# A change to a kernel

A Trainium2 kernel in Tile for eight cores. Each change is traced through the code before it is run; then its result is given, and at the end why.

## The inputs

From the reference program:

~~~python
kernel_name = 'mk_macaron_d1_jaxref_r8_ca2da3'
_drawn_inputs = setup_float32
def setup_float32(seed: int=0):
    np.random.seed(seed)
    _w = jnp.asarray
    def _L0_attn_setup():
        import jax, jax.numpy as jnp
        import numpy as np
        HEADS = 16
        def _split_heads(t, h):
            b, y, hd = t.shape
            d = hd // h
            return t.reshape(b, y, h, d).transpose(0, 2, 1, 3).reshape(b * h, y, d)
        def _merge_heads(t, b, h):
            bh, y, d = t.shape
            return t.reshape(b, h, y, d).transpose(0, 2, 1, 3).reshape(b, y, h * d)
        key = jax.random.key(0)
        ks = jax.random.split(key, 5)
        B, S, D = (8, 512, 128)
        scale = 1.0 / np.sqrt(D)
        x = jax.random.normal(ks[0], (B, S, D), dtype=jnp.float32)
        Wq = jax.random.normal(ks[1], (D, D), dtype=jnp.float32) * scale
        Wk = jax.random.normal(ks[2], (D, D), dtype=jnp.float32) * scale
        Wv = jax.random.normal(ks[3], (D, D), dtype=jnp.float32) * scale
        Wo = jax.random.normal(ks[4], (D, D), dtype=jnp.float32) * scale
        return {'x': x, 'Wq': Wq, 'Wk': Wk, 'Wv': Wv, 'Wo': Wo}
    _L0_attn_in = _L0_attn_setup()
    def _L0_ffn_setup():
        import jax, jax.numpy as jnp
        import numpy as np
        B, S, DIM = (4, 256, 128)
        E, K, HID = (8, 2, 512)
        key = jax.random.key(0)
        ks = jax.random.split(key, 8)
        init = lambda k, sh: jax.random.normal(k, sh, jnp.float32) * 0.02
        return {'x': jax.random.normal(ks[0], (B, S, DIM), jnp.float32), 'gate_w': init(ks[1], (DIM, E)), 'gate_b': jnp.zeros((E,), jnp.float32), 'w1': init(ks[2], (E, DIM, HID)), 'b1': jnp.zeros((E, HID), jnp.float32), 'w2': init(ks[3], (E, HID, DIM)), 'b2': jnp.zeros((E, DIM), jnp.float32), 'ws1': init(ks[4], (DIM, HID)), 'bs1': jnp.zeros((HID,), jnp.float32), 'ws2': init(ks[5], (HID, DIM)), 'bs2': jnp.zeros((DIM,), jnp.float32)}
    _L0_ffn_in = _L0_ffn_setup()
    _d = {'L0_attn_x': _L0_attn_in['x'], 'L0_attn_Wq': _L0_attn_in['Wq'], 'L0_attn_Wk': _L0_attn_in['Wk'], 'L0_attn_Wv': _L0_attn_in['Wv'], 'L0_attn_Wo': _L0_attn_in['Wo'], 'L0_ffn_gate_w': _L0_ffn_in['gate_w'], 'L0_ffn_gate_b': _L0_ffn_in['gate_b'], 'L0_ffn_w1': _L0_ffn_in['w1'], 'L0_ffn_b1': _L0_ffn_in['b1'], 'L0_ffn_w2': _L0_ffn_in['w2'], 'L0_ffn_b2': _L0_ffn_in['b2'], 'L0_ffn_ws1': _L0_ffn_in['ws1'], 'L0_ffn_bs1': _L0_ffn_in['bs1'], 'L0_ffn_ws2': _L0_ffn_in['ws2'], 'L0_ffn_bs2': _L0_ffn_in['bs2']}
    _x0 = _d['L0_attn_x']
    _d['L0_attn_x'] = jax.random.normal(jax.random.fold_in(jax.random.key(0), 1), (32, 256, 128), dtype=_x0.dtype)
    del _x0
    return _d
def setup_float32(seed=0):
    import zlib
    import numpy as np
    out = dict(_drawn_inputs(seed))
    spreads = {'L0_ffn_gate_b': (0.0, 0.1),
     'L0_ffn_b1': (0.0, 0.416),
     'L0_ffn_b2': (0.0, 0.1),
     'L0_ffn_bs1': (0.0, 0.317),
     'L0_ffn_bs2': (0.0, 0.1)}
    factors = {}
    for name, (base, spread) in spreads.items():
        noise = np.random.default_rng([zlib.crc32(name.encode()), seed]).standard_normal(out[name].shape)
        drawn = base * np.exp(spread * noise) if base else spread * noise
        out[name] = jnp.asarray(drawn.astype(out[name].dtype))
    for name, factor in factors.items():
        out[name] = (out[name] * factor).astype(out[name].dtype)
    return out
def setup_inputs():
    return {k: jnp.asarray(v).astype(jnp.bfloat16) for k, v in setup_float32(0).items()}
~~~

## The kernel

This version passes the check below. Lines that stand in the diff are not repeated here, as marked.

~~~python
import numpy as np
import ml_dtypes
from concourse import mybir
F32 = mybir.dt.float32
B16 = mybir.dt.bfloat16
U16 = mybir.dt.uint16
U32 = mybir.dt.uint32
A = mybir.AluOpType
ACTF = mybir.ActivationFunctionType
AX = mybir.AxisListType
ET = mybir.EngineType
EPS = 1e-5
NU = 4
def input_shard_spec():
    return {"L0_attn_x": (("core_a", "core_b", "hbm"), None, None)}
def _consts():
    p = np.arange(128)
    R = np.zeros((128, 32))
    R[p, (127 - p) // 4] = 16.0 ** ((127 - p) % 4)
    iota = np.repeat(np.arange(8)[None, :], 128, 0)
    cen = np.eye(128)
    cen[127, :] = -1.0
# ... lines 23 to 50 stand in the diff
        for k in r:
            if k in self.avail:
                o["ext"] = max(o["ext"], self.avail[k])
            if k in self.writer:
                o["deps"].add(self.writer[k])
            assert k in self.avail or k in self.writer, k
        for k in w:
            o["deps"].update(self.readers.get(k, ()))
            if k in self.writer:
                o["deps"].add(self.writer[k])
        for k in r:
            self.readers.setdefault(k, []).append(o["i"])
        for k in w:
            self.writer[k] = o["i"]
            self.readers[k] = []
        o["deps"].discard(o["i"])
# ... lines 67 to 73 stand in the diff
            for d in o["deps"]:
                succ[d].append(o["i"])
        pend_rel = {}
        for o in ops:
            for k in o["rel"]:
                pend_rel[k] = pend_rel.get(k, 0) + 1
# ... lines 80 to 86 stand in the diff
                for cls, key in o["acq"]:
# ... lines 88 to 113 stand in the diff
            done[i] = (f, eng, o["lat"])
            for k in o["rel"]:
                rel_t[k] = max(rel_t.get(k, (0.0, eng)), (f, eng))
                pend_rel[k] -= 1
# ... lines 118 to 123 stand in the diff
                    ready.add(j)
        assert len(done) == len(ops)
        return max(f for f, _, _ in done.values())
def kernel(tc, ins, outs):
    nc = tc.nc
    x_in = ins["L0_attn_x"]
# ... lines 130 to 137 stand in the diff
        def T(name, shape, dt=B16):
# ... lines 139 to 154 stand in the diff
            DT[0] += cost
# ... lines 156 to 169 stand in the diff
        dma(gb[:], g["gate_b"][:].unsqueeze(0), key="gb")
        W1 = [T(f"W1{h}", [128, 4, 512]) for h in "AB"]
        def ld_w1(h):
            for j in range(4):
                e0, d0 = (j % 2) * 4, 64 * h + (j // 2) * 32
                nr = 31 if h == 1 and j >= 2 else 32
# ... lines 176 to 189 stand in the diff
        def ld_w2(j):
            e0, js = (j % 2) * 4, j // 2
            dma(W2[32 * j:32 * j + 32],
                g["w2"][e0:e0 + 4, js * 256:js * 256 + 256, :].rearrange("e (g m) d -> g e m d", m=8),
                cost=0.8, key="W2")
        b2s = T("b2s", [9, 128])
        dma(b2s[0:8], g["b2"][:, :], key="b2s")
        dma(b2s[8:9], g["bs2"][:].unsqueeze(0), key="b2s")
        ld_w2(0)
        ld_w2(1)
        ld_x(2)
        ld_w2(2)
        ld_w2(3)
        ld_x(3)
# ... lines 204 to 209 stand in the diff
        cen = c16[:, 168:296]
        e127 = c16[0:1, 296:424]
        c32 = c16[:, 424:490].bitcast(F32)
# ... lines 213 to 220 stand in the diff
        XT = per("XT", [128, 256])
        CB = per("CB", [128, 2, 64])
        ghl = T("ghl", [128, 2, 8])
        R127 = T("R127", [128, 8, 512])
        ws1 = T("ws1", [128, 512])
        wT = T("wT", [128, 3, 128])
        BB = T("BB", [128, 2, 128])
# ... lines 228 to 234 stand in the diff
            if e == "A":
# ... lines 236 to 241 stand in the diff
            V.memset(XT[0][96:128], 1.0)
            V.memset(XA[0][64:128], 0.0)
# ... lines 244 to 269 stand in the diff
            PE.matmul(o, e127, gb[:], start=False, stop=True)
        pl.op([("PE", 0.1, 0)], pgate, r=["c16", "gt", "gb"], w=["pgd"], acq=("ms", "pgd"), prio=-20)
        pl.op([("V", 0.07, 0)], lambda e, P: V.tensor_copy(ghl[:, 0, :], P["pgd"][:, 0:8]), r=["pgd"], w=["ghi"], prio=-20)
        pl.op([("V", 0.07, 0)], lambda e, P: V.tensor_tensor(ghl[:, 1, :], P["pgd"][:, 0:8], ghl[:, 0, :], op=A.subtract),
              r=["pgd", "ghi"], w=["ghl"], rel=["pgd"], prio=-20)
        for q in (4, 5, 6, 7, 0, 1, 2, 3):
            pl.op([("PE", 0.43, 0)], lambda e, P, q=q: PE.matmul(P[f"pr{q}"], sel[:, q, :], w127[:], start=True, stop=True),
                  r=["sel", "w127"], w=[f"pr{q}"], acq=("mm", f"pr{q}"), prio=-10)
            pl.op([("A", 0.48, 0), ("V", 0.6, 0.15)], lambda e, P, q=q: copy(e, R127[:, q, :], P[f"pr{q}"]),
# ... lines 279 to 292 stand in the diff
        bbsel = T("bbsel", [9, 192])
# ... lines 294 to 302 stand in the diff
                PE.transpose(P["pwt"].bitcast(B16)[:, i * 128:(i + 1) * 128], wqkvo[:, i, :], ident)
        pl.op([("PE", 0.25, 0)], pwt, r=["wqkvo", "c16"], w=["pwt"], acq=("ms", "pwt"), prio=5)
        pl.op([("A", 0.37, 0)], lambda e, P: ACT.copy(wT[:].rearrange("p b d -> p (b d)"), P["pwt"].bitcast(B16)[:, 0:384]),
              r=["pwt"], w=["wT"], rel=["pwt"], prio=5)
        def layernorm(n, xt, xk, pr):
            st, mv = T("st" + n, [128, 2, 6], F32), T("mv" + n, [128, 2, 2], F32)
            ve, rs, xn = T("ve" + n, [128, 2], F32), T("rs" + n, [128, 2], F32), T("xn" + n, [128, 2, 128])
            for b in range(2):
                pl.op([("V", 0.2, 0)], lambda e, P, b=b: V.bn_stats(st[:, b, :], xt[:, b, :]), r=[xk[b]], w=[f"st{n}{b}"], prio=pr)
            for b in range(2):
                pl.op([("V", 0.075, 0)], lambda e, P, b=b: V.bn_aggr(mv[:, b, :], st[:, b, :]), r=[f"st{n}{b}"], w=[f"mv{n}{b}"], prio=pr)
            pl.op([("V", 0.07, 0)], lambda e, P: V.tensor_scalar(ve[:], mv[:, :, 1], EPS, None, op0=A.add),
                  r=[f"mv{n}0", f"mv{n}1"], w=["ve" + n], prio=pr)
            pl.op([("G", 0.66, 0)], lambda e, P: G_.tensor_tensor(rs[:], ve[:], nhalf[:], op=A.pow),
                  r=["ve" + n, "setup"], w=["rs" + n], prio=pr)
            for b in range(2):
                pl.op([("V", 0.24, 0)], lambda e, P, b=b: V.tensor_scalar(xn[:, b, :], xt[:, b, :], mv[:, b, 0:1], rs[:, b:b + 1],
                                                                         op0=A.subtract, op1=A.mult),
                      r=[xk[b], f"mv{n}{b}", "rs" + n], w=[f"xn{n}{b}"], prio=pr)
            return xn
        def transp(n, xn, pr):
            def f(e, P):
                o = P["pT" + n].bitcast(B16)
                for b in range(2):
                    PE.transpose(o[:, b * 128:(b + 1) * 128], xn[:, b, :], ident)
            pl.op([("PE", 0.16, 0)], f, r=[f"xn{n}0", f"xn{n}1", "c16"], w=["pT" + n], acq=("ms", "pT" + n), prio=pr)
        def prep(n, u, xt, xk, pr):
# ... lines 330 to 336 stand in the diff
            def gate(e, P):
                for b in range(2):
                    for i in range(2):
                        PE.matmul(P["pg" + n][:, b * 8:b * 8 + 8], xT[:, b * 128:(b + 1) * 128], ghl[:, i, :],
                                  start=(i == 0), stop=(i == 1))
            pl.op([("PE", 0.1, 0)], gate, r=[f"xT{u}", "ghl"], w=["pg" + n], acq=("ms", "pg" + n), prio=pr)
            mx, ix = T("mx" + n, [128, 2, 8], F32), T("ix" + n, [128, 2, 8], U32)
            rt, tags = T("rt" + n, [128, 2, 2, 32]), T("tags" + n, [128, 3, 2, 32], U16)
            hs = T("hs" + n, [128, 4, 256])
            def fmax(e, P):
                for b in range(2):
                    V.max(mx[:, b, :], P["pg" + n][:, b * 8:b * 8 + 8])
            def fidx(e, P):
                for b in range(2):
                    V.max_index(ix[:, b, :], mx[:, b, :], P["pg" + n][:, b * 8:b * 8 + 8])
            pl.op([("V", 0.15, 0)], fmax, r=["pg" + n], w=["mx" + n], prio=pr)
            pl.op([("V", 0.16, 0)], fidx, r=["pg" + n, "mx" + n], w=["ix" + n], rel=["pg" + n], prio=pr)
            ixv = ix[:, :, 0:2].rearrange("p b k -> p k b")
            pl.op([("V", 0.2, 0)], lambda e, P: V.tensor_tensor(
                rt[:], Rm.unsqueeze(1).unsqueeze(1).to_broadcast([128, 2, 2, 32]),
                ixv.unsqueeze(3).to_broadcast([128, 2, 2, 32]), op=A.mult), r=["ix" + n, "c16"], w=["rt" + n], prio=pr)
            def tagmm(e, P):
                o = P["pt" + n]
                r2 = rt[:].rearrange("p k b n -> p (k b n)")
                PE.matmul(o[:, 0:128], ones[:, 0, :], r2, start=True, stop=True)
                PE.matmul(o[:, 128:192], ones[:, 1, :], r2[:, 0:64], start=True, stop=False)
# ... lines 363 to 369 stand in the diff
            pl.op([("V", 0.07, 0)], lambda e, P: V.tensor_tensor(d[:], mx[:, :, 0], mx[:, :, 1], op=A.subtract),
                  r=["mx" + n], w=["d" + n], prio=pr + 1)
            pl.op([("A", 0.1, 0)], lambda e, P: ACT.activation(th[:], d[:], ACTF.Tanh, scale=0.5), r=["d" + n], w=["th" + n], prio=pr)
            def fcw(e, P):
                V.tensor_scalar(cw[:, 0, :], th[:], 0.5, 0.5, op0=A.mult, op1=A.add)
                V.tensor_scalar(cw[:, 1, :], th[:], -0.5, 0.5, op0=A.mult, op1=A.add)
            pl.op([("V", 0.14, 0)], fcw, r=["th" + n], w=["cw" + n], prio=pr + 1)
            pl.op([("V", 0.1, 0)], lambda e, P: V.tensor_tensor(
                oh[:], iota8.unsqueeze(1).unsqueeze(1).to_broadcast([128, 2, 2, 8]),
                ixv.unsqueeze(3).to_broadcast([128, 2, 2, 8]), op=A.is_equal), r=["ix" + n, "c16"], w=["oh" + n], prio=pr + 2)
            pl.op([("G", 0.2, 0)], lambda e, P: G_.tensor_tensor(
                ohc[:], oh[:], cw[:].unsqueeze(3).to_broadcast([128, 2, 2, 8]), op=A.mult),
                r=["oh" + n, "cw" + n], w=["ohc" + n], prio=pr + 2)
            pl.op([("G", 0.18, 0)], lambda e, P: G_.tensor_tensor(CB[u][:, :, 0:8], ohc[:, 0], ohc[:, 1], op=A.add),
                  r=["ohc" + n, f"CBi{u}"], w=[f"CB{u}"], prio=pr + 2)
            pl.op([("PE", 0.08, 0)], lambda e, P: PE.transpose(
                P["pc" + n].bitcast(B16)[:, 0:128], CB[u][:].rearrange("p b n -> p (b n)"), ident),
                r=[f"CB{u}", "c16"], w=["pc" + n], acq=("ms", "pc" + n), prio=pr + 2)
            pl.op([("V", 0.13, 0), ("A", 0.2, 0.05)], lambda e, P: copy(e, cT[:], P["pc" + n].bitcast(B16)[:, 0:128]),
                  r=["pc" + n], w=["cT" + n], rel=["pc" + n], prio=pr + 2)
            for c in range(2):
                def sh(e, P, c=c):
                    for i in range(2):
                        PE.matmul(P[f"sh{n}{c}"][:, i * 256:(i + 1) * 256], ws1[:, (2 * c + i) * 128:(2 * c + i + 1) * 128], xT[:],
                                  start=True, stop=True)
                pl.op([("PE", 0.27, 0)], sh, r=[f"xT{u}", "ws1"], w=[f"sh{n}{c}"], acq=("mm", f"sh{n}{c}"), prio=pr + 3)
                pl.op([("A", 0.48, 0)], lambda e, P, c=c: ACT.activation(
                    hs[:, 2 * c:2 * c + 2, :], P[f"sh{n}{c}"].rearrange("p (c t) -> p c t", c=2), ACTF.Gelu),
                    r=[f"sh{n}{c}"], w=[f"hs{n}{c}"], rel=[f"sh{n}{c}"], prio=pr + 3)
            return dict(tags=tags, cw=cw, cT=cT, hs=hs)
        def ffn(n, u, b, D, xt, xk, xo, ok, pr):
            nb = f"{n}{b}"
# ... lines 402 to 413 stand in the diff
                def sc(e, P, k=k):
                    if e == "V":
# ... lines 416 to 432 stand in the diff
            for i in range(2):
                def m2(e, P, i=i):
# ... lines 435 to 447 stand in the diff
            xn = layernorm(n, x1[u], x1k, pr)
            Gb, Ab, Pb, Rb, Mb, xT = (T(t + n, [128, 128]) for t in ("Gb", "Ab", "Pb", "Rb", "Mb", "xTd"))
            xT = T("xTa" + n, [128, 256])
            zm, zc, mz = T("zm" + n, [128, 16, 8], F32), T("zc" + n, [128, 8], F32), T("mz" + n, [128, 1], F32)
            t, den, rd, ez = (T(s + n, [128, 8], F32) for s in ("tz", "den", "rd", "ez"))
            sz, rz = T("sz" + n, [128, 1], F32), T("rz" + n, [128, 1], F32)
            def pe(key, r, f, dur=0.09):
                pl.op([("PE", dur, 0)], f, r=r, w=[key + n], acq=("ms", key + n), prio=pr)
            def ev_(key, dst, wkey):
                pl.op([("V", 0.2, 0), ("A", 0.2, 0.06)], lambda e, P: copy(e, dst[:], P[key + n][:, 0:128]),
                      r=[key + n], w=[wkey + n], rel=[key + n], prio=pr)
            def fG(e, P):
                for s in range(2):
                    PE.matmul(P["pG" + n][:, 0:128], xn[:, s, :], xn[:, s, :], start=(s == 0), stop=(s == 1))
            pe("pG", [f"xn{n}0", f"xn{n}1"], fG, 0.16)
            ev_("pG", Gb, "Gb")
            pe("pA", ["Gb" + n, "wT"], lambda e, P: PE.matmul(P["pA" + n][:, 0:128], Gb[:], wT[:, 0, :], start=True, stop=True))
            ev_("pA", Ab, "Ab")
            pe("pZ", ["Ab" + n, "wT"], lambda e, P: PE.matmul(P["pZ" + n][:, 0:128], wT[:, 1, :], Ab[:], start=True, stop=True))
            pl.op([("V", 0.2, 0)], lambda e, P: V.tensor_tensor(
                zm[:], P["pZ" + n][:, 0:128].rearrange("p (a j) -> p a j", a=16),
                maskS.unsqueeze(2).to_broadcast([128, 16, 8]), op=A.mult), r=["pZ" + n, "c16"], w=["zm" + n], rel=["pZ" + n], prio=pr)
            transp(n, xn, pr + 0.5)
            pl.op([("A", 0.26, 0.0), ("V", 0.2, 0.1)], lambda e, P: copy(e, xT[:], P["pT" + n].bitcast(B16)[:, 0:256]),
                  r=["pT" + n], w=["xTa" + n], rel=["pT" + n], prio=pr + 0.5)
            pl.op([("V", 0.2, 0)], lambda e, P: V.tensor_reduce(zc[:], zm[:].rearrange("p a j -> p j a"), axis=AX.X, op=A.add),
                  r=["zm" + n], w=["zc" + n], prio=pr)
            pl.op([("V", 0.08, 0)], lambda e, P: V.tensor_reduce(mz[:], zc[:], axis=AX.X, op=A.max, negate=True),
                  r=["zc" + n], w=["mz" + n], prio=pr)
            pl.op([("A", 0.19, 0)], lambda e, P: ACT.activation(t[:], zc[:], ACTF.Tanh, bias=mz[:]), r=["zc" + n, "mz" + n], w=["tz" + n], prio=pr)
            pl.op([("V", 0.07, 0)], lambda e, P: V.tensor_scalar(den[:], t[:], -1.0, 1.0, op0=A.mult, op1=A.add),
                  r=["tz" + n], w=["den" + n], prio=pr)
            pl.op([("V", 0.12, 0)], lambda e, P: V.reciprocal(rd[:], den[:]), r=["den" + n], w=["rd" + n], prio=pr)
            pl.op([("V", 0.08, 0)], lambda e, P: V.tensor_scalar(ez[:], rd[:], -0.5, None, op0=A.add, op1=A.add, accum_out=sz[:]),
                  r=["rd" + n], w=["ez" + n], prio=pr)
            pl.op([("V", 0.075, 0)], lambda e, P: V.reciprocal(rz[:], sz[:]), r=["ez" + n], w=["rz" + n], prio=pr)
            pl.op([("V", 0.2, 0)], lambda e, P: V.scalar_tensor_tensor(
                Pb[:].rearrange("p (a j) -> p a j", a=16), ez[:].unsqueeze(1).to_broadcast([128, 16, 8]), rz[:],
                mask1.unsqueeze(2).to_broadcast([128, 16, 8]), op0=A.mult, op1=A.mult),
                r=["ez" + n, "rz" + n, "c16"], w=["Pb" + n], prio=pr)
            pe("pR", ["Pb" + n, "wqkvo"], lambda e, P: PE.matmul(P["pR" + n][:, 0:128], Pb[:], wqkvo[:, 3, :], start=True, stop=True))
            ev_("pR", Rb, "Rb")
            pe("pM", ["Rb" + n, "wT"], lambda e, P: PE.matmul(P["pM" + n][:, 0:128], Rb[:], wT[:, 2, :], start=True, stop=True))
            ev_("pM", Mb, "Mb")
            def fO(e, P):
                for b in range(2):
                    PE.matmul(P["pO" + n][:, b * 128:(b + 1) * 128], xT[:, b * 128:(b + 1) * 128], Mb[:], start=True, stop=True)
            pe("pO", ["xTa" + n, "Mb" + n], fO, 0.16)
            for b in range(2):
                pl.op([("V", 0.2, 0)], lambda e, P, b=b: V.tensor_tensor(
# ... lines 498 to 518 stand in the diff
            xk = [f"x{u}", f"x{u}"]
            x1k, x2k, x3k = ([f"x{i}{u}0", f"x{i}{u}1"] for i in (1, 2, 3))
            DD[u] = prep(f"f{u}", u, xs[u], xk, DU * u - 8 if u else -30)
            for b in range(2):
                ffn(f"f{u}", u, b, DD[u], xs[u], xk, x1[u], x1k, DU * (u + b / 2))
        for u in range(NU):
            x1k, x2k, x3k = ([f"x{i}{u}0", f"x{i}{u}1"] for i in (1, 2, 3))
            attn(f"a{u}", u, DU * u + 4)
# ... lines 527 to 534 stand in the diff
~~~

## The check

Each version is built for the chip and then run in the instruction-level simulator with its race detector on. The run must end, and the outputs must be finite and agree with the reference within bounds. A version can fail by a data race, a semaphore race, a deadlock, NaN or inf, wrong values, a read of memory that it has not written, or a refusal by the build. The simulator fills memory that was never written with NaN and refuses most reads of bytes that still belong to an earlier tile. Tile gives a tile its slot at its first write; tiles of one tag take their slots in the order in which the code first writes them, while other ready work may be reordered; a deadlock over slots is found when the kernel is built. The race detector takes semaphore waits and drains, with what follows from them, as order. Queue order serves between TensorE's matmuls and transposes, except in the row-tile case below; on another engine it does not order a compute instruction's write after an earlier compute instruction's read, whatever the distance. It also counts as data races, when nothing orders them, two engines on one PSUM bank and 32-partition quadrant, reads included; two matmuls from different row tiles of one tiling mode into one bank and quadrant; and two Pool instructions in which different Q7 cores both read or both write the same 16 partitions, the cores being counted from each operand's start partition. A wait on an engine's compute instruction covers its earlier compute instructions. Most reads of SBUF or PSUM bytes last written under another tensor's name are refused, padding included.

## Change 1, to the kernel above

~~~diff
--- before.py
+++ after.py
@@ -23,28 +23,31 @@
     cen[127, 127] = 0.0
     e127 = np.zeros((128, 128))
     e127[0, 127] = 1.0
-    k = p[:, None]
-    sel = [(k == 4 * ((p[None, :] // 32) % 2) + q) * 1.0 for q in range(4)]
-    sel += [s * ((p[None, :] != 95) & (p[None, :] != 127)) for s in sel]
-    sel = np.concatenate(sel, 1)[:8].astype(ml_dtypes.bfloat16)
     mask = (p[:, None] // 8 == np.arange(16)[None, :]) * (0.5 / np.sqrt(8.0))
     mask1 = (p[:, None] // 8 == np.arange(16)[None, :]) * 1.0
     off = (((p // 32) % 2) * 8 * 0x1111)[:, None]
     c32 = np.concatenate([off, mask, mask1], 1).astype(np.float32)
     c16 = np.concatenate([np.eye(128), R, iota, cen, e127], 1).astype(ml_dtypes.bfloat16)
     c16 = np.concatenate([c16, c32.view(np.uint16).view(ml_dtypes.bfloat16)], 1)
+    k = p[:8, None]
+    sel = [(k == 4 * ((p[None, :] // 32) % 2) + q) * 1.0 for q in range(4)]
+    sel += [s * ((p[None, :] != 95) & (p[None, :] != 127)) for s in sel]
+    sel = np.concatenate(sel, 1).astype(ml_dtypes.bfloat16)
     return c16, sel
 class Planner:
     XHOP = 0.19
     SHOP = 0.06
+    LOOK = 0.0
     def __init__(self):
+        self.busy = {}
         self.ops, self.writer, self.readers, self.avail, self.slots = [], {}, {}, {}, {}
     def hop(self, a, b):
         return self.XHOP if a != b else 0.0 if a == "PE" else self.SHOP
     def ext(self, key, t):
         self.avail[key] = t
-    def pool(self, cls, aps):
-        self.slots[cls] = [[0.0, "PE", ap] for ap in aps]
+    def banks(self, aps, caps):
+        self.bank = [[0.0, "PE", ap] for ap in aps]
+        self.slots = {cls: [[0.0, "PE", None] for _ in range(n)] for cls, n in caps.items()}
     def op(self, alts, fn, r=(), w=(), acq=None, rel=(), prio=0.0, lat=0.0):
         acq = () if acq is None else [acq] if isinstance(acq, tuple) else acq
         o = dict(i=len(self.ops), alts=alts, fn=fn, acq=acq, rel=rel, prio=prio, lat=lat, deps=set(), ext=0.0)
@@ -67,7 +70,7 @@
         self.ops.append(o)
     def run(self):
         ops = self.ops
-        free, done, held = {}, {}, {}
+        free, done, held, toks = dict(self.busy), {}, {}, {}
         left = [len(o["deps"]) for o in ops]
         succ = [[] for _ in ops]
         for o in ops:
@@ -80,7 +83,7 @@
         rel_t = {}
         ready = {o["i"] for o in ops if not left[o["i"]]}
         while ready:
-            best = None
+            cands = []
             for i in ready:
                 o = ops[i]
                 got = []
@@ -88,26 +91,37 @@
                     cand = [s for s in self.slots[cls] if s[0] is not None]
                     if not cand:
                         break
-                    got.append((key, min(cand, key=lambda s: s[0])))
+                    tok = min(cand, key=lambda s: s[0])
+                    cand = [s for s in self.bank if s[0] is not None]
+                    if not cand:
+                        break
+                    got.append((key, min(cand, key=lambda s: s[0]), tok))
                 if len(got) < len(o["acq"]):
                     continue
+                base = o["ext"]
+                for _, s, k in got:
+                    base = max(base, k[0])
+                best = None
                 for eng, dur, pen in o["alts"]:
-                    t = max(free.get(eng, 0.0), o["ext"])
-                    for _, s in got:
+                    t = max(free.get(eng, 0.0), base)
+                    for _, s, _k in got:
                         t = max(t, s[0] + self.hop(s[1], eng))
                     for d in o["deps"]:
                         f, e, l = done[d]
                         t = max(t, f + l + self.hop(e, eng))
-                    key2 = (t + pen, o["prio"], i)
-                    if best is None or key2 < best[0]:
-                        best = (key2, i, eng, dur, t, got)
-            assert best is not None, "no op can be placed"
-            _, i, eng, dur, t, got = best
+                    if best is None or t + pen < best[0]:
+                        best = (t + pen, t, eng, dur)
+                cands.append((best[1], o["prio"], i, best[2], best[3], got))
+            assert cands, "no op can be placed"
+            first = min(cands)
+            _, _, i, eng, dur, got = min((c for c in cands if c[3] == first[3] and c[0] <= first[0] + self.LOOK), key=lambda c: (c[1], c[0], c[2]))
+            t = next(c[0] for c in cands if c[2] == i)
             o = ops[i]
             ready.discard(i)
-            for k, s in got:
+            for k, s, tok in got:
                 held[k] = s
-                s[0] = None
+                toks[k] = tok
+                s[0] = tok[0] = None
             o["fn"](eng, {k: s[2] for k, s in held.items()})
             f = t + dur
             free[eng] = f
@@ -118,6 +132,7 @@
                 if not pend_rel[k]:
                     s = held.pop(k)
                     s[0], s[1] = rel_t[k]
+                    toks.pop(k)[0] = s[0]
             for j in succ[i]:
                 left[j] -= 1
                 if not left[j]:
@@ -130,8 +145,8 @@
     out = outs[0]
     g = {k.replace("L0_ffn_", "").replace("L0_attn_", ""): v for k, v in ins.items()}
     c16_np, sel_np = _consts()
+    sel_d = nc.inline_tensor(sel_np, name="sel")
     c16_d = nc.inline_tensor(c16_np, name="c16")
-    sel_d = nc.inline_tensor(sel_np, name="sel")
     V, G_, ACT, PE, SP = nc.vector, nc.gpsimd, nc.scalar, nc.tensor, nc.sync
     pl = Planner()
     with tc.sbuf_pool(name="cst", bufs=1) as C, tc.psum_pool(name="ps", bufs=1) as PS:
@@ -139,16 +154,11 @@
             return C.tile(shape, dt, name=name)
         def per(name, shape, dt=B16, n=NU):
             return [T(f"{name}{i}", shape, dt) for i in range(n)]
-        mmb = [PS.tile([128, 512], F32, name=f"mm{i}") for i in range(4)]
-        htb = [PS.tile([128, 8, 128], B16, name=f"ht{i}") for i in range(1)]
-        msb = [PS.tile([128, 2, 256], F32, name=f"msb{i}") for i in range(2)]
-        acb = PS.tile([128, 4, 128], F32, name="accs")
-        pl.pool("mm", [t[:] for t in mmb])
-        pl.pool("ht", [t[:] for t in htb])
-        pl.pool("ms", [msb[i // 2][:, i % 2, :] for i in range(4)])
-        pl.pool("accg", [None])
-        pl.pool("acc", [acb[:, i, :] for i in range(4)])
+        bk = [PS.tile([128, 512], F32, name=f"bk{i}") for i in range(8)]
+        pl.banks([t[:] for t in bk], dict(mm=4, ht=2, ms=3, acc=2))
         xs = per("x", [128, 2, 128])
+        loads = tc.manual_schedule(engines={ET.SP})
+        loads.__enter__()
         DT = [1.5]
         def dma(dst, src, cost=0.37, key=None):
             SP.dma_start(dst, src)
@@ -156,14 +166,19 @@
             if key:
                 pl.ext(key, DT[0] + 0.3)
         def ld_x(u):
-            dma(xs[u][:], x_in[u].rearrange("(p s) d -> p s d", s=2), key=f"x{u}")
+            pat = "(p s) d -> p s d" if u < NU - 1 else "(s p) d -> p s d"
+            dma(xs[u][:], x_in[u].rearrange(pat, s=2), key=f"x{u}")
         ld_x(0)
-        w127 = T("w127", [8, 512])
-        dma(w127[:], g["w1"][:, 127, :], key="w127")
-        sel = T("sels", [8, 8, 128])
-        dma(sel[:], sel_d[:].rearrange("k (q p) -> k q p", q=8), key="sel")
+        w127 = T("w127", [128, 512])
+        sel = T("sels", [128, 8, 128])
+        ones = T("ones", [128, 3, 128])
+        V.memset(ones[:, 0], 1.0)
+        V.memset(w127[:], 0.0)
+        V.memset(sel[:], 0.0)
         c16 = T("c16s", list(c16_np.shape))
         dma(c16[:], c16_d[:], key="c16")
+        dma(w127[0:8], g["w1"][:, 127, :], key="w127")
+        dma(sel[0:8], sel_d[:].rearrange("k (q p) -> k q p", q=8), key="sel")
         gt = T("gt", [128, 8])
         dma(gt[:], g["gate_w"][:, :], key="gt")
         gb = T("gb", [1, 8])
@@ -176,14 +191,13 @@
                 dma(W1[h][32 * j:32 * j + nr], g["w1"][e0:e0 + 4, d0:d0 + nr, :].rearrange("e g n -> g e n"),
                     cost=0.4, key=f"W1{h}")
         ld_w1(1)
-        dma(W1[1][95:96], g["b1"][0:4, :].unsqueeze(0), key="W11")
-        dma(W1[1][127:128], g["b1"][4:8, :].unsqueeze(0), key="W11")
+        dma(W1[1][95:128:32], g["b1"][:, :].rearrange("(e q) n -> e q n", e=2), key="W11")
         ld_w1(0)
+        ld_x(1)
         ws1r = T("ws1r", [128, 512])
         dma(ws1r[:], g["ws1"][:, :], key="ws1r")
         bs1 = T("bs1", [1, 512])
         dma(bs1[:], g["bs1"][:].unsqueeze(0), key="bs1")
-        ld_x(1)
         ws2 = T("ws2", [128, 4, 128])
         dma(ws2[:], g["ws2"][:, :].rearrange("(c p) d -> p c d", c=4), key="ws2")
         W2 = T("W2", [128, 4, 8, 128])
@@ -204,6 +218,7 @@
         wqkvo = T("wqkvo", [128, 4, 128])
         for i, nme in enumerate(["Wq", "Wk", "Wo", "Wv"]):
             dma(wqkvo[:, i, :], g[nme][:, :], key="wqkvo")
+        loads.__exit__(None, None, None)
         ident = c16[:, 0:128]
         Rm = c16[:, 128:160]
         iota8 = c16[:, 160:168]
@@ -213,8 +228,10 @@
         off = c32[:, 0:1]
         maskS = c32[:, 1:17]
         mask1 = c32[:, 17:33]
-        ones = T("ones", [128, 3, 128])
         nhalf = T("nhalf", [128, 2], F32)
+        pl.ext("ones0", 0.3)
+        pl.busy["V"] = 1.1
+        pl.busy["SP"] = 12.5
         wrm = T("wrm", [128, 2])
         XA = per("XA", [128, 256])
         XB = per("XB", [128, 256])
@@ -228,7 +245,7 @@
         x1 = per("x1_", [128, 2, 128], F32)
         x2 = per("x2_", [128, 2, 128], F32)
         x3 = per("x3_", [128, 2, 128])
-        ev = per("ev", [128, 8, 256])
+        ev = per("ev", [128, 8, 256], n=NU - 1) + per("evh", [64, 8, 256], n=2)
         def eng(e):
             return {"V": V, "G": G_, "A": ACT}[e]
         def copy(e, o, i):
@@ -236,6 +253,7 @@
                 ACT.copy(o, i)
             else:
                 eng(e).tensor_copy(o, i)
+        pl.busy["G"] = 1.65
         def setup(e, P):
             V.memset(wrm[:], 0.0)
             V.memset(nhalf[:], -0.5)
@@ -244,26 +262,28 @@
             V.memset(XB[0][0:64], 0.0)
             V.memset(CB[0][:], 0.0)
             V.memset(CB[0][:, :, 8:9], 1.0)
-            V.memset(ones[:, 0:2], 1.0)
+            V.memset(ones[:, 1, 0:64], 1.0)
             V.memset(ones[:, 1, 64:128], 0.0)
             V.memset(ones[:, 2, 0:64], 0.0)
             V.memset(ones[:, 2, 64:128], 1.0)
-        pl.op([("V", 0.9, 0)], setup, w=["setup", "XTi0", "XAi0", "XBi0", "CBi0"], prio=-99)
+        pl.op([("V", 1.0, 0)], setup, w=["setup", "XTi0", "XAi0", "XBi0", "CBi0"], prio=-99)
         def warm(e, P):
             ACT.activation(wrm[:, 1:2], wrm[:, 0:1], ACTF.Gelu)
         pl.op([("A", 1.5, 0)], warm, r=["setup"], prio=-99)
         for u in range(1, NU):
-            def setu(e, P, u=u):
-                G_.memset(XT[u][96:128], 1.0)
-                G_.memset(XA[u][64:128], 0.0)
-                G_.memset(XB[u][0:64], 0.0)
-                G_.memset(CB[u][:], 0.0)
-                G_.memset(CB[u][:, :, 8:9], 1.0)
-            pl.op([("G", 0.9, 0)], setu, w=[f"XTi{u}", f"XAi{u}", f"XBi{u}", f"CBi{u}"], prio=-50 if u < 3 else -2)
-        for i in range(64):
-            pl.op([("PE", 0.108, 0)], lambda e, P, i=i: PE.matmul(
-                P[f"fl{i}"].bitcast(F32).rearrange("p a b -> p (a b)")[:, 0:128], ones[:, 0, :], ones[:, 0, :], start=True, stop=True),
-                r=["setup"], acq=("ht", f"fl{i}"), rel=[f"fl{i}"], prio=1000)
+            alts = [("V", 0.16, 0.02), ("G", 0.26, 0)]
+            pl.ext(f"late{u}", (0.0, 0.0, 9.0, 12.0)[u])
+            pl.op(alts, lambda e, P, u=u: eng(e).memset(XT[u][96:128], 1.0), r=[f"late{u}"], w=[f"XTi{u}"], prio=u - 3)
+            pl.op(alts, lambda e, P, u=u: eng(e).memset(XA[u][64:128], 0.0), r=[f"late{u}"], w=[f"XAi{u}"], prio=u - 3)
+            pl.op(alts, lambda e, P, u=u: eng(e).memset(XB[u][0:64], 0.0), r=[f"late{u}"], w=[f"XBi{u}"], prio=u - 3)
+            def setcb(e, P, u=u):
+                eng(e).memset(CB[u][:], 0.0)
+                eng(e).memset(CB[u][:, :, 8:9], 1.0)
+            pl.op([("V", 0.2, 0.02), ("G", 0.4, 0)], setcb, r=[f"late{u}"], w=[f"CBi{u}"], prio=u - 3)
+        for i in range(100):
+            pl.op([("PE", 0.108 if i < 36 else 0.06, 0)], lambda e, P, i=i: PE.matmul(
+                P[f"fl{i}"][:, 0:128], ones[:, 0, :], ones[:, 0, :], start=True, stop=True),
+                r=["ones0"], acq=("ht", f"fl{i}"), rel=[f"fl{i}"], prio=1000 + i)
         def pgate(e, P):
             o = P["pgd"][:, 0:8]
             PE.matmul(o, cen, gt[:], start=True, stop=False)
@@ -279,14 +299,14 @@
                   r=[f"pr{q}"], w=[f"R{q}"], rel=[f"pr{q}"], prio=-10)
         for h in (1, 0):
             for q in range(4):
-                pl.op([("V", 0.335, 0), ("G", 1.1, 0.3)],
+                pl.op([("V", 0.335, 0), ("G", 1.1, 0.2)],
                       lambda e, P, q=q, h=h: eng(e).tensor_tensor(W1[h][:, q], W1[h][:, q], R127[:, 4 * h + q], op=A.subtract),
                       r=[f"W1{h}", f"R{4 * h + q}"], w=[f"W1{h}{q}"], prio=-8 - h)
         def pws(e, P):
             PE.matmul(P["pws"], cen, ws1r[:], start=True, stop=False)
             PE.matmul(P["pws"], e127, bs1[:], start=False, stop=True)
-        pl.op([("PE", 0.7, 0)], pws, r=["c16", "ws1r", "bs1"], w=["pws"], acq=("mm", "pws"), prio=-7)
-        pl.op([("A", 0.48, 0)], lambda e, P: ACT.copy(ws1[:], P["pws"]), r=["pws"], w=["ws1"], rel=["pws"], prio=-7)
+        pl.op([("PE", 0.7, 0)], pws, r=["c16", "ws1r", "bs1"], w=["pws"], acq=("mm", "pws"), prio=1)
+        pl.op([("A", 0.48, 0)], lambda e, P: ACT.copy(ws1[:], P["pws"]), r=["pws"], w=["ws1"], rel=["pws"], prio=1)
         def pbb(e, P):
             for b in range(2):
                 PE.matmul(P["pbb"][:, b * 128:(b + 1) * 128], bbsel[0:9, 64 - 64 * b:192 - 64 * b], b2s[:], start=True, stop=True)
@@ -294,9 +314,9 @@
         def mkbb(e, P):
             G_.memset(bbsel[:], 0.0)
             G_.tensor_copy(bbsel[:, 64:73], c16[0:9, 0:9])
-        pl.op([("G", 0.3, 0)], mkbb, r=["c16"], w=["bbsel"], prio=2)
+        pl.op([("G", 0.3, 0)], mkbb, r=["c16", "late2"], w=["bbsel"], prio=2)
         pl.op([("PE", 0.2, 0)], pbb, r=["bbsel", "b2s"], w=["pbb"], acq=("ms", "pbb"), prio=0)
-        pl.op([("A", 0.27, 0)], lambda e, P: ACT.copy(BB[:].rearrange("p b d -> p (b d)"), P["pbb"]),
+        pl.op([("A", 0.27, 0)], lambda e, P: ACT.copy(BB[:].rearrange("p b d -> p (b d)"), P["pbb"][:, 0:256]),
               r=["pbb"], w=["BB"], rel=["pbb"], prio=0)
         def pwt(e, P):
             for i in range(3):
@@ -330,7 +350,7 @@
             xn = layernorm(n, xt, xk, pr)
             transp(n, xn, pr)
             xT, xa, xb = XT[u], XA[u], XB[u]
-            pl.op([("V", 0.2, 0)], lambda e, P: V.tensor_copy(xT[0:127], P["pT" + n].bitcast(B16)[0:127, 0:256]),
+            pl.op([("V", 0.2, 0), ("A", 0.27, 0.1)], lambda e, P: copy(e, xT[0:127], P["pT" + n].bitcast(B16)[0:127, 0:256]),
                   r=["pT" + n, f"XTi{u}"], w=[f"xT{u}"], rel=["pT" + n], prio=pr)
             pl.op([("G", 0.34, 0)], lambda e, P: G_.tensor_copy(xa[0:64], xT[0:64]), r=[f"xT{u}", f"XAi{u}"], w=[f"xa{u}"], prio=pr)
             pl.op([("G", 0.34, 0)], lambda e, P: G_.tensor_copy(xb[64:128], xT[64:128]), r=[f"xT{u}", f"XBi{u}"], w=[f"xb{u}"], prio=pr)
@@ -363,7 +383,12 @@
                 PE.matmul(o[:, 128:192], ones[:, 2, :], r2[:, 64:128], start=False, stop=True)
             pl.op([("PE", 0.16, 0)], tagmm, r=["rt" + n, "setup"], w=["pt" + n], acq=("ms", "pt" + n), prio=pr)
             tf = tags[:].rearrange("p k b n -> p (k b n)")
-            pl.op([("V", 0.325, 0)], lambda e, P: V.tensor_scalar(tf, P["pt" + n][:, 0:192], off, None, op0=A.add),
+            def ftag(e, P):
+                if e == "V":
+                    V.tensor_scalar(tf, P["pt" + n][:, 0:192], off, None, op0=A.add)
+                else:
+                    ACT.activation(tf, P["pt" + n][:, 0:192], ACTF.Identity, bias=off)
+            pl.op([("V", 0.325, 0), ("A", 0.3, 0.05)], ftag,
                   r=["pt" + n, "c16"], w=["tags" + n], rel=["pt" + n], prio=pr)
             d, th, cw = T("d" + n, [128, 2], F32), T("th" + n, [128, 2], F32), T("cw" + n, [128, 2, 2], F32)
             oh, ohc, cT = T("oh" + n, [128, 2, 2, 8], F32), T("ohc" + n, [128, 2, 2, 8], F32), T("cT" + n, [128, 128])
@@ -402,12 +427,11 @@
             h, hT = T("h" + nb, [128, 8, 2, 64]), T("hT" + nb, [128, 8, 128])
             tags, cw, sl = D["tags"], D["cw"], slice(b * 128, (b + 1) * 128)
             for k in range(2):
-                def m1a(e, P, k=k):
-                    PE.matmul_sparse(P[f"m{nb}{k}"], XA[u][:, sl], tags[:, k, b, :], W1[0][:], start=True, stop=False)
-                    PE.matmul_sparse(P[f"m{nb}{k}"], XB[u][:, sl], tags[:, k, b, :], W1[1][:], start=False, stop=True)
-                pl.op([("PE", 0.53, 0)], m1a,
-                      r=[f"xa{u}", f"xb{u}", "tags" + n] + [f"W1{i}{q}" for i in range(2) for q in range(4)],
-                      w=[f"m{nb}{k}"], acq=("mm", f"m{nb}{k}"), prio=pr)
+                for i, (X, xk_) in enumerate(((XB, "xb"), (XA, "xa"))):
+                    pl.op([("PE", 0.265, 0)], lambda e, P, k=k, i=i, X=X: PE.matmul_sparse(
+                        P[f"m{nb}{k}"], X[u][:, sl], tags[:, k, b, :], W1[1 - i][:], start=(i == 0), stop=(i == 1)),
+                        r=[f"{xk_}{u}", "tags" + n] + [f"W1{1 - i}{q}" for q in range(4)] + ([f"m{nb}{k}_0"] if i else []),
+                        w=[f"m{nb}{k}"] if i else [f"m{nb}{k}_0"], acq=None if i else ("mm", f"m{nb}{k}"), prio=pr - 0.01 * i)
                 pl.op([("A", 0.48, 0)], lambda e, P, k=k: ACT.activation(
                     h[:, :, k, :], P[f"m{nb}{k}"].rearrange("p (j m) -> p m j", m=8), ACTF.Gelu),
                     r=[f"m{nb}{k}"], w=[f"hg{nb}{k}"], rel=[f"m{nb}{k}"], prio=pr)
@@ -416,17 +440,23 @@
                         V.tensor_scalar(h[:, :, k, :], h[:, :, k, :], cw[:, k, b:b + 1], None, op0=A.mult)
                     else:
                         G_.tensor_scalar(h[:, :, k, :], h[:, :, k, :], cw[:, k, b:b + 1], 1.0, op0=A.mult, op1=A.mult)
-                pl.op([("V", 0.263, 0.35), ("G", 0.66, 0)], sc, r=[f"hg{nb}{k}", "cw" + n], w=[f"h{nb}{k}"], prio=pr)
-            def tr(e, P):
-                for m in range(8):
-                    PE.transpose(P["ht" + nb][:, m, :], h[:, m].rearrange("p k j -> p (k j)"), ident)
-            pl.op([("PE", 0.55, 0)], tr, r=[f"h{nb}0", f"h{nb}1", "c16"], w=["ht" + nb], acq=("ht", "ht" + nb), prio=pr + 0.1)
-            for i in range(2):
-                pl.op([("V", 0.331, 0), ("A", 0.48, 0.1)],
-                      lambda e, P, i=i: copy(e, hT[:, 4 * i:4 * i + 4], P["ht" + nb][:, 4 * i:4 * i + 4]),
-                      r=["ht" + nb], w=[f"hT{nb}{i}"], rel=["ht" + nb], prio=pr)
+                pl.op([("V", 0.263, 0.35), ("G", 0.66, 0)] if n != f"s{NU - 1}" else [("V", 0.263, 0), ("G", 0.66, 0.3)], sc, r=[f"hg{nb}{k}", "cw" + n], w=[f"h{nb}{k}"], prio=pr)
+            if n[0] == "f":
+                pl.op([("SP", 1.2, 0)], lambda e, P: SP.dma_start_transpose(hT[:], h[:].rearrange("p m k j -> p (m k j)")),
+                      r=[f"h{nb}0", f"h{nb}1"], w=[f"hT{nb}0", f"hT{nb}1"], prio=pr, lat=1.5)
+            else:
+                for i in range(2):
+                    hk = f"ht{nb}{i}"
+                    def tr(e, P, i=i, hk=hk):
+                        o = P[hk].bitcast(B16).rearrange("p (m t) -> p m t", m=8)
+                        for m in range(4):
+                            PE.transpose(o[:, m, :], h[:, 4 * i + m].rearrange("p k j -> p (k j)"), ident)
+                    pl.op([("PE", 0.27, 0)], tr, r=[f"h{nb}0", f"h{nb}1", "c16"], w=[hk], acq=("ht", hk), prio=pr + 0.1)
+                    pl.op([("V", 0.331, 0), ("A", 0.48, 0.1)],
+                          lambda e, P, i=i, hk=hk: copy(e, hT[:, 4 * i:4 * i + 4].rearrange("p m t -> p (m t)"), P[hk].bitcast(B16)[:, 0:512]),
+                          r=[hk], w=[f"hT{nb}{i}"], rel=[hk], prio=pr)
             def s2(e, P):
-                o = P["o" + nb]
+                o = P["o" + nb][:, 0:128]
                 for c in range(4):
                     PE.matmul(o, D["hs"][:, c, sl], ws2[:, c, :], start=(c == 0), stop=False)
                 PE.matmul(o, D["cT"][:], BB[:, b, :], start=False, stop=False)
@@ -435,13 +465,13 @@
                     if i == 0:
                         s2(e, P)
                     for m in range(4 * i, 4 * i + 4):
-                        PE.matmul_sparse(P["o" + nb], hT[:, m, :], tags[:, 2, b, :], W2[:, :, m, :], start=False, stop=(m == 7))
+                        PE.matmul_sparse(P["o" + nb][:, 0:128], hT[:, m, :], tags[:, 2, b, :], W2[:, :, m, :], start=False, stop=(m == 7))
                 if i == 0:
                     pl.op([("PE", 0.62, 0)], m2, r=[f"hT{nb}0", "W2", "tags" + n, f"hs{n}0", f"hs{n}1", "ws2", "cT" + n, "BB"],
-                          w=["o2" + nb], acq=[("acc", "o" + nb), ("accg", "og" + nb)], prio=pr - 0.3)
+                          w=["o2" + nb], acq=("acc", "o" + nb), prio=pr - 0.3)
                 else:
-                    pl.op([("PE", 0.28, 0)], m2, r=[f"hT{nb}1", "o2" + nb], w=["o3" + nb], rel=["og" + nb], prio=pr - 9)
-            pl.op([("V", 0.2, 0)], lambda e, P: V.scalar_tensor_tensor(xo[:, b, :], P["o" + nb], 0.5, xt[:, b, :], op0=A.mult, op1=A.add),
+                    pl.op([("PE", 0.28, 0)], m2, r=[f"hT{nb}1", "o2" + nb], w=["o3" + nb], prio=pr - 9)
+            pl.op([("V", 0.2, 0)], lambda e, P: V.scalar_tensor_tensor(xo[:, b, :], P["o" + nb][:, 0:128], 0.5, xt[:, b, :], op0=A.mult, op1=A.add),
                   r=["o3" + nb, xk[b]], w=[ok[b]], rel=["o" + nb], prio=pr - 1)
         def attn(n, u, pr):
             x1k, x2k = [f"x1{u}0", f"x1{u}1"], [f"x2{u}0", f"x2{u}1"]
@@ -498,21 +528,18 @@
                     x2[u][:, b, :], P["pO" + n][:, b * 128:(b + 1) * 128], x1[u][:, b, :], op=A.add),
                     r=["pO" + n, x1k[b]], w=[x2k[b]], rel=["pO" + n], prio=pr)
         ov = out[:, :, :].rearrange("(r u) (p s) d -> u p r s d", u=NU, s=2)
-        def gather(u, bs):
-            n = len(bs) * 128
-            dst = ev[u][:].rearrange("p (b r) d -> p b (r d)", b=1)[:, 0, :] if n == 256 else None
-            e_ = ev[u][:] if n == 256 else T(f"evh{u}{bs[0]}", [128, 8, 128])[:]
+        coll = {}
+        def gather(i, u, bs):
             def f(e, P):
-                with tc.collective(replica_groups=[list(range(8))], shared_outs=[e_], sems=1) as cc:
-                    (recv,) = cc.sems
-                    cc.remote_dma_broadcast_einops(e_, x3[u][:, bs[0]:bs[0] + len(bs)].rearrange("p b d -> p (b d)"),
-                                                   remote_sem=recv, repeat="R p f -> S p R f")
-                    cc.wait_inc(recv, 16, acquire=[e_])
-                if n == 256:
-                    SP.dma_start(out=ov[u].rearrange("p r s d -> p r (s d)"), in_=e_)
-                else:
-                    SP.dma_start(out=ov[u][:, :, bs[0], :], in_=e_)
-            pl.op([("G", 0.3, 0)], f, r=[f"x3{u}{b}" for b in bs], prio=90)
+                cc = coll["cc"]
+                pat = "R p f -> S p R f" if len(bs) == 2 else "R (q t) f -> S q R (t f)"
+                cc.remote_dma_broadcast_einops(ev[i][:], x3[u][:, bs[0]:bs[-1] + 1].rearrange("p b d -> p (b d)"),
+                                               remote_sem=cc.sems[i], repeat=pat, sizes={} if len(bs) == 2 else {"t": 2})
+                cc.wait_inc(cc.sems[i], 16, acquire=[ev[i][:]])
+                o = ov[u].rearrange("p r s d -> p r (s d)") if len(bs) == 2 else oh[u][bs[0]]
+                SP.dma_start(out=o, in_=ev[i][:])
+            pl.op([("G", 0.1, 0)], f, r=[f"x3{u}{b}" for b in bs], prio=90)
+        oh = out[:, :, :].rearrange("(r u) (s q t) d -> u s q r (t d)", u=NU, s=2, t=2)
         DU = 5.6
         DD, EE = {}, {}
         for u in range(NU):
@@ -527,8 +554,13 @@
             EE[u] = prep(f"s{u}", u, x2[u], x2k, DU * u + 5)
             for b in range(2):
                 ffn(f"s{u}", u, b, EE[u], x2[u], x2k, x3[u], x3k, DU * (4 + u + b / 2))
-            for bs in ([0], [1]) if u == NU - 1 else ([0, 1],):
-                gather(u, bs)
-        with tc.manual_schedule(engines={ET.PE, ET.DVE, ET.Activation, ET.Pool}):
-            end = pl.run()
+            if u < NU - 1:
+                gather(u, u, [0, 1])
+            else:
+                gather(u, u, [0])
+                gather(u + 1, u, [1])
+        with tc.collective(replica_groups=[list(range(8))], shared_outs=[t[:] for t in ev], sems=NU + 1) as cc:
+            coll["cc"] = cc
+            with tc.manual_schedule(engines={ET.PE, ET.DVE, ET.Activation, ET.Pool, ET.SP}):
+                end = pl.run()
         print("planned", end)
~~~

### Trace

1. Inventory of the diff, in order.
- `_consts`: `sel` is built on 8 rows from the start.
- `Planner`: one `bank` list plus per-class tokens, `busy`, `LOOK`, and a two-level choice.
- PSUM: tiles mm/ht/msb/acb become eight `bk` tiles.
- Loads: an SP manual schedule, `(s p)` for u=3, `w127`/`sel` on 128 partitions, one strided `b1` DMA.
- Setup memsets are split over V and G; 100 filler matmuls; priorities change.
- ACT alternatives for the xT copy and the tags.
- `m1a` is split in two, XB first.
- hT of the first FFN comes from `SP.dma_start_transpose`; the second FFN uses PE transposes into two banks.
- `accg` goes; the output operands are sliced `[:, 0:128]`.
- One collective with 5 semaphores surrounds the run; u=3 goes out as two `[64, 8, 256]` gathers.

2. `sel`: `k = p[:8, None]` gives [8,128] per entry, and eight entries concatenated give [8,1024], equal to the old `[:8]` slice. `sel_d[:].rearrange("k (q p) -> k q p", q=8)` is [8,8,128] and lands in `sel[0:8]`. Rows 8 to 127 of `sel` and `w127` are zeroed by `V.memset` first. Both operands of `PE.matmul(P[f"pr{q}"], sel[:, q, :], w127[:])` are therefore written over K=128, the added products being zero. DMA after memset on the same tile is an overlap that Tile's tracking orders.

3. `ones`: slab 0 is filled by the early memset; slab 1 by 0:64 = 1 and 64:128 = 0; slab 2 as before. All 384 columns are written. Fillers read only slab 0.

4. `W1[1][95:128:32]` names partitions 95 and 127, shape [2,4,512]; the source `"(e q) n -> e q n"` with e=2 is [2,4,512]. Row 95 takes experts 0-3 and row 127 experts 4-7, as the two removed DMAs did. The partition step lies in dim 0, which is legal.

5. PSUM: 8 tiles of 512 fp32 are 8 × 2 KiB, exactly the partition's 16 KiB. Can the planner run out of banks? Tokens are mm 4 + ht 2 + ms 3 + acc 2 = 11 against 8 banks, so all may be held. The `ms` and `ht` holders, fillers aside, are drained by V or ACT operations with no acquire. An `acc` holder waits for hT1; in the second FFN that needs an `ht` bank, and with both acc taken six banks remain for self-draining classes. An mm holder waits for the XA half, hence for W1[0] and pr0..3, which themselves need mm tokens. Four `m..._0` holders before pr0..3 would stick. However, `m..._0` needs tags through layernorm, gate and W1[1]'s four subtractions, while pr operations need only `sel` and `w127` and carry prio -10. pr0..3 follow pr4..7 directly and each is drained by one copy, so they finish well before the first tags.

6. Accumulation over banks: for `m`, i=0 has start=True with XB and `W1[1]`, and i=1 has stop=True with XA and `W1[0]`. The pairing is unchanged, and key `m{nb}{k}_0` orders the halves. Can another `start` clear the bits in between? The bank stays held until the Gelu releases it, so no other group enters. For `o`, c=0 starts, and the eight sparse matmuls add to `[:, 0:128]` in a bank held until the final V operation. Without `accg` two groups may be open, but in different banks. The Trainium skill's PSUM page limits the bit clearing to the bank written.

7. Two-bank transposes: `o` is viewed as [128,8,128] bf16; m=0..3 fill columns 0..511, and the copy reads `[:, 0:512]` into `hT[:, 4i:4i+4]`. For i=1 the source is `h[:, 4+m]`, again into columns 0..511. Every read byte is written under the same tile.

8. ACT alternative for tags: input fp32 PSUM, `bias=off` an fp32 [128,1], output u16. The largest value is 0x7777 + 0x8888 = 65535, exact in fp32. Legal. The `xT[0:127]` copy by ACT starts at partition 0, and row 127 keeps the memset's 1.0.

9. Memsets on either V or G: XT 96:128, XA 64:128, XB 0:64, CB whole. For G, the later copies write `xa[0:64]` and `xb[64:128]`, disjoint from the zeroed halves. The two CB memsets start at the same partition, so the same cores do both. Between those two no Pool conflict appears.

10. DMA transpose: `h` viewed as [128,1024], column m·128 + (k j), to `hT[p, m, t]`. Wanted is `hT[kj, m, t] = h[t, m, kj]`, the block-wise transpose. bf16, SBUF destination, SP queue: the constraints on the Trainium skill's DMA page hold (2-byte, HWDGE, multiple of 16). One queue issues every transpose, so no second transpose stream exists. Can remote writes overlap? Transposes belong to `f` units; gathers need x3, after the second FFN. Tile serializes transposes against remote-DMA sends. Whether incoming writes are covered too is not visible.

11. Token order for u=3: loaded as token = s·128 + p. The attention uses `pG` summed over both s and all p, invariant to token permutation, and then acts per token; the FFN is per token. Output: `oh[u][s]` is [q, r, (t d)], token s·128 + 2q + t. The gather's source `R (q t) f` has p = 2q + t and reaches `S q R (t f)`, so `ev[3]` and `ev[4]` of [64,8,256] match `oh[3][0]` and `oh[3][1]`. The name `oh` in `prep` is local; the kernel's own is set before `run`.

12. Does `(q t)` break the SBUF partition rule? The source is split into partition pairs, and a plain three-dim SBUF pattern with t stepping a partition would be mis-addressed by the DGE. How `remote_dma_broadcast_einops` issues this split is not in the printed lines; it may use separate transfers. This is an open risk.

13. Semaphores: `sems=NU + 1` gives five, indices 0..4, each with one broadcast and one `wait_inc(…, 16, …)`, the count the removed code used. None is reused. The Pool wait blocks later Pool work and SP's output DMA, but the senders need only work emitted earlier, in the same order on all cores. No cycle.

14. Keys: `late1..3` and `ones0` are registered through `ext` before use; `late2` exists before `mkbb`. `toks.pop(k)` matches every held key. Filler tokens return at once.

15. Forecast: no printed line yields a certain fault. The riskiest new access is the `(q t)` broadcast source. Its indices agree with `oh`, which closes the values, while its lowering stays unseen. Transposes inside the open collective come second. A pass is the likelier result.

Verdict before the run: it passes the check (chance of passing: 66 in 100).

### Result

The version failed with a data race.

~~~text
   bass_rust.RaceCondition: Serialization hazard on a cycle of cores: each core sends the next a remote DMA, all can be in flight at once, and on each core one crossbar transpose can be in flight together with the DMA that arrives and the one it sends.
   core 0 > core 1: I-449 (complete once core 1's semaphore $255 >= 12); core 1's transpose I-635 (complete once core 1's semaphore $118 >= 64)
   core 1 > core 0: I-449 (complete once core 0's semaphore $255 >= 4); core 0's transpose I-635 (complete once core 0's semaphore $118 >= 64)
~~~

## Trying a fix

The message pairs one remote DMA, I-449, sent by core 0 to core 1 and by core 1 to core 0, with transpose I-635 on each core. I-449 completes at $255 >= 12 on core 1 and >= 4 on core 0; I-635 at $118 >= 64 on either. The change brings in the only crossbar transposes, `SP.dma_start_transpose(hT[:], ...)` for the `f` units, eight per core, inside the collective that now surrounds `pl.run()`; I-449 is likely one of its broadcasts. No wait keeps a core's transpose clear of both the arriving and the outgoing write, which closes the erratum's cycle. A repair must order them apart or remove one side. Keys on `gather` would leave the ready signals open. The PE branch, already used by the `s` units, removes every transpose from the cycle.

~~~diff
--- before.py
+++ after.py
@@ -442,18 +442,14 @@
                         G_.tensor_scalar(h[:, :, k, :], h[:, :, k, :], cw[:, k, b:b + 1], 1.0, op0=A.mult, op1=A.mult)
                 pl.op([("V", 0.263, 0.35), ("G", 0.66, 0)] if n != f"s{NU - 1}" else [("V", 0.263, 0), ("G", 0.66, 0.3)], sc, r=[f"hg{nb}{k}", "cw" + n], w=[f"h{nb}{k}"], prio=pr)
-            if n[0] == "f":
-                pl.op([("SP", 1.2, 0)], lambda e, P: SP.dma_start_transpose(hT[:], h[:].rearrange("p m k j -> p (m k j)")),
-                      r=[f"h{nb}0", f"h{nb}1"], w=[f"hT{nb}0", f"hT{nb}1"], prio=pr, lat=1.5)
-            else:
-                for i in range(2):
-                    hk = f"ht{nb}{i}"
-                    def tr(e, P, i=i, hk=hk):
-                        o = P[hk].bitcast(B16).rearrange("p (m t) -> p m t", m=8)
-                        for m in range(4):
-                            PE.transpose(o[:, m, :], h[:, 4 * i + m].rearrange("p k j -> p (k j)"), ident)
-                    pl.op([("PE", 0.27, 0)], tr, r=[f"h{nb}0", f"h{nb}1", "c16"], w=[hk], acq=("ht", hk), prio=pr + 0.1)
-                    pl.op([("V", 0.331, 0), ("A", 0.48, 0.1)],
-                          lambda e, P, i=i, hk=hk: copy(e, hT[:, 4 * i:4 * i + 4].rearrange("p m t -> p (m t)"), P[hk].bitcast(B16)[:, 0:512]),
-                          r=[hk], w=[f"hT{nb}{i}"], rel=[hk], prio=pr)
+            for i in range(2):
+                hk = f"ht{nb}{i}"
+                def tr(e, P, i=i, hk=hk):
+                    o = P[hk].bitcast(B16).rearrange("p (m t) -> p m t", m=8)
+                    for m in range(4):
+                        PE.transpose(o[:, m, :], h[:, 4 * i + m].rearrange("p k j -> p (k j)"), ident)
+                pl.op([("PE", 0.27, 0)], tr, r=[f"h{nb}0", f"h{nb}1", "c16"], w=[hk], acq=("ht", hk), prio=pr + 0.1)
+                pl.op([("V", 0.331, 0), ("A", 0.48, 0.1)],
+                      lambda e, P, i=i, hk=hk: copy(e, hT[:, 4 * i:4 * i + 4].rearrange("p m t -> p (m t)"), P[hk].bitcast(B16)[:, 0:512]),
+                      r=[hk], w=[f"hT{nb}{i}"], rel=[hk], prio=pr)
             def s2(e, P):
                 o = P["o" + nb][:, 0:128]
~~~

No printed line then issues a crossbar transpose, so this cycle cannot form. Sixteen more `ht` acquisitions compete for eight banks, yet each is drained by a copy that acquires nothing, and two `acc` holders leave six banks. No SBUF or PSUM tile is added. The remaining risk is a fault that the first one hid, above all in the `(q t)` broadcast source or in the new bank order; a pass is the likelier outcome. Chance of passing: 77 in 100.

The patched version passed the check.

The run confirms that without the crossbar transposes no cycle is left, and the check passes; nothing was run on a chip. The patch cures the fault but gives up the change's DMA transposes. That I-449 is "likely one of its broadcasts" is not shown: a ready signal from the collective's entry fits too. Peers need no ordering of their own: where each core's sends, ready signals included, wait for its own transposes, the cycle cannot close. Keys on `gather` would still not reach the ready signals. Entering the collective after the last transpose is another place to mend.

## Why change 1 failed

The deciding rule is in the message and in the Trainium skill's hang guide: remote writes, semaphore-only ones included, must not close a cycle of cores that transpose meanwhile. The change's `with tc.collective(...)` is entered before any transpose is emitted, so its ready signals are not held behind them. Before the change the kernel used `PE.transpose` only, so its remote writes had no crossbar transpose to meet.

A chip could be harmed: for transposes overlapping remote DMAs that a core both sends and receives, the guide records a hard DMA hang on trn2. This kernel on a chip: not run.

The trace in hindsight. Step 10 had the place and let it go. It held that "gathers need x3, after the second FFN", which orders a unit's gather only after that same unit's transposes: the x3 of u=0 does not depend on the `f` transposes of u=3. It also looked only at gathers and never at the line `with tc.collective(...) as cc:` standing before `pl.run()`, whose entry precedes all eight transposes. It then leaned on serialization against sends and left arriving writes open, though the hang guide counts both. Step 15 named transposes inside the open collective as a second risk, yet forecast a pass.

Step 13 is false where the wait "blocks later Pool work": `wait_inc` by default only declares the count, and later accesses to the buffers in `acquire=` wait.

Step 12's open risk, the `(q t)` broadcast source, stands unchanged in the patched version, so it fails nothing in this check.

To carry over. When a change adds DMA transposes to a kernel with a collective, list every remote write from the collective's entry on, ready signals included, and find what keeps them from closing a cycle with the transposes: each core's sends wait for its own transposes, or the remote writes are finished before the transposes start.
